# A change to a kernel

A Trainium2 kernel in raw Bass. Each change is traced through the code before it is run; then its result is given, and at the end why.

## The inputs

From the reference program:

~~~python
kernel_name = 'mk_seq_preln_d1_jaxref_r4_f49497'
_drawn_inputs = setup_inputs
def setup_inputs(seed: int=0):
    np.random.seed(seed)
    _w = jnp.asarray
    def _L0_attn_setup():
        import jax, jax.numpy as jnp
        import numpy as np
        D_MODEL = 512
        GN_EPS = 1e-05
        key = jax.random.key(seed)
        ks = jax.random.split(key, 6)
        B, T, D = (4, 512, D_MODEL)
        s = 1.0 / np.sqrt(D)
        return {'x': jax.random.normal(ks[0], (B, T, D), dtype=jnp.float32), 'Wr': jax.random.normal(ks[1], (D, D), dtype=jnp.float32) * s, 'Wk': jax.random.normal(ks[2], (D, D), dtype=jnp.float32) * s, 'Wv': jax.random.normal(ks[3], (D, D), dtype=jnp.float32) * s, 'Wo': jax.random.normal(ks[4], (D, D), dtype=jnp.float32) * s, 'decay': jnp.ones((D,), dtype=jnp.float32) * 0.99, 'gn_weight': jnp.ones((D,), dtype=jnp.float32), 'gn_bias': jnp.zeros((D,), dtype=jnp.float32)}
    _L0_attn_in = _L0_attn_setup()
    def _L0_ffn_setup():
        import jax, jax.numpy as jnp
        import numpy as np
        E = 64
        K = 4
        H = 512
        I = 384
        C = 64
        B, S = (1, 512)
        key = jax.random.key(seed)
        ks = jax.random.split(key, 8)
        sh = 1.0 / np.sqrt(H).astype(np.float32)
        si = 1.0 / np.sqrt(I).astype(np.float32)
        return {'x': jax.random.normal(ks[0], (B, S, H), jnp.float32), 'w_router': jax.random.normal(ks[1], (E, H), jnp.float32) * sh, 'w_gate': jax.random.normal(ks[2], (E, H, I), jnp.float32) * sh, 'w_up': jax.random.normal(ks[3], (E, H, I), jnp.float32) * sh, 'w_down': jax.random.normal(ks[4], (E, I, H), jnp.float32) * si, 'w_sh_gate': jax.random.normal(ks[5], (H, I), jnp.float32) * sh, 'w_sh_up': jax.random.normal(ks[6], (H, I), jnp.float32) * sh, 'w_sh_down': jax.random.normal(ks[7], (I, H), jnp.float32) * si}
    _L0_ffn_in = _L0_ffn_setup()
    _d = {'L0_attn_x': _L0_attn_in['x'], 'L0_attn_Wr': _L0_attn_in['Wr'], 'L0_attn_Wk': _L0_attn_in['Wk'], 'L0_attn_Wv': _L0_attn_in['Wv'], 'L0_attn_Wo': _L0_attn_in['Wo'], 'L0_attn_decay': _L0_attn_in['decay'], 'L0_attn_gn_weight': _L0_attn_in['gn_weight'], 'L0_attn_gn_bias': _L0_attn_in['gn_bias'], 'L0_ffn_w_router': _L0_ffn_in['w_router'], 'L0_ffn_w_gate': _L0_ffn_in['w_gate'], 'L0_ffn_w_up': _L0_ffn_in['w_up'], 'L0_ffn_w_down': _L0_ffn_in['w_down'], 'L0_ffn_w_sh_gate': _L0_ffn_in['w_sh_gate'], 'L0_ffn_w_sh_up': _L0_ffn_in['w_sh_up'], 'L0_ffn_w_sh_down': _L0_ffn_in['w_sh_down']}
    _x0 = _d['L0_attn_x']
    _d['L0_attn_x'] = jax.random.normal(jax.random.fold_in(jax.random.key(seed), 1), (2, 1024, 512), dtype=_x0.dtype)
    del _x0
    return _d
def setup_inputs(seed=0):
    import zlib
    import numpy as np
    out = dict(_drawn_inputs(seed))
    spreads = {'L0_attn_decay': (0.9900000095367432, 0.2),
     'L0_attn_gn_weight': (1.0, 0.2),
     'L0_attn_gn_bias': (0.0, 0.1)}
    factors = {}
    for name, (base, spread) in spreads.items():
        noise = np.random.default_rng([zlib.crc32(name.encode()), seed]).standard_normal(out[name].shape)
        drawn = base * np.exp(spread * noise) if base else spread * noise
        out[name] = jnp.asarray(drawn.astype(out[name].dtype))
    for name, factor in factors.items():
        out[name] = (out[name] * factor).astype(out[name].dtype)
    return out
~~~

## The kernel

This version passes the check below. Parts that the changes do not touch are left out, as marked.

~~~python
import math
from contextlib import ExitStack
import concourse.bass as bass
from concourse import mybir
F32 = mybir.dt.float32
F32R = mybir.dt.float32r
U32 = mybir.dt.uint32
I32 = mybir.dt.int32
BF16 = mybir.dt.bfloat16
F16 = mybir.dt.float16
ALU = mybir.AluOpType
ACT = mybir.ActivationFunctionType
AX = mybir.AxisListType
P = 128
SEQS, T, D = 2, 1024, 512
TOKENS = SEQS * T
KC = D // P
TILES = T // P
HALF = 512
STEPS = KC * T // HALF
E, TOPK, I, C = 64, 4, 384, 64
# ... lines 22 to 40 left out
def moe_block(nc, x, wr, wk, wv, wo, decay, gn_w, gn_b, w_router, w_gate, w_up, w_down,
# ... lines 42 to 45 left out
    with ExitStack() as ctx:
        def sem(name):
            return ctx.enter_context(nc.semaphore(name))
        def sem2(name):
            return [sem(f"{name}{u}") for u in range(2)]
        bank = [ctx.enter_context(nc.psum_tensor(f"bank{i}", [P, 512], F32)) for i in range(8)]
        ps_r, ps_k, ps_v, ps_t = bank[0:2], bank[2:4], bank[4:6], bank[6:8]
        ps_y, ps_l, ps_mean = [ps_r[0], ps_v[0], ps_r[1], ps_v[1]], ps_k, ps_k[1]
        ps_g, ps_u, ps_xt, ps_ht, ps_d = bank[0:2], bank[2:4], bank[4], bank[5], bank[6:8]
# ... lines 55 to 60 left out
        def tile(name, shape, dt=F32, at=None):
            size = 4
            for n in shape[1:]:
                size *= n
            return nc.alloc_sbuf_tensor_at(name, shape, dt, offset=room((size + 31) // 32 * 32) if at is None else at)
# ... lines 66 to 117 left out
        xwT_ring = [tile(f"xwT{i}", [P, KC, P], at=a) for i, a in enumerate((rx_at, rx_at + 2048, vx_at, vx_at + 2048))]
        xwT_late = [tile(f"xwT_late{i}", [P, KC, P], at=(wo_at + 4 * ROW * 4, wo_at + 2 * ROW * 4, wo_at + 2 * ROW * 4 + 2048, st_at)[i]) for i in range(4)]
        xwT = [xwT_ring[n % 2] for n in range(TILES)] + xwT_ring + xwT_late
        stats = tile("stats", [P, 6])
        mv = [tile(f"mv{u}", [P, 2]) for u in range(4)]
        var_eps = [tile(f"var_eps{u}", [P, 1]) for u in range(4)]
        rstd = [tile(f"rstd{u}", [P, 1]) for u in range(4)]
        neg_mean = [tile(f"neg_mean{u}", [P, 1]) for u in range(4)]
        shift = [tile(f"shift{u}", [P, 1]) for u in range(4)]
        gstats = tile("gstats", [P, STEPS, 6])
        gmv = tile("gmv", [P, 2])
        gtmp = tile("gtmp", [P, 4])
        grstd, grow = tile("grstd", [P, 1]), tile("grow", [P, 1])
        logits_at = room(TILES * (E + 4) * 4)
        logits = tile("logits", [P, TILES, E + 4], at=logits_at)
        top8 = tile("top8", [P, TILES, 8])
        pick8 = tile("pick8", [P, TILES, 8])
# ... lines 135 to 140 stand in the diff
        slots = tile("slots", [E, C], at=xin_at + 512)
        bump = tile("bump", [E, C], at=xin_at + 768)
        tok2 = tile("tok2", [E, 2, C], at=xin_at)
        tok_half = tile("tok_half", [E, C], F16, at=xin_at + 1024)
        pair_idx = tile("pair_idx", [P, E // 2], U32)
        pair_tok = tile("pair_tok", [P, E // 2])
        midx = [[tile(f"midx{r}{u}", [P, 1], U32) for u in range(2)] for r in range(3)]
        twice = tile("twice", [P, 1])
        also, first_idx = tile("also", [P, 1]), tile("first_idx", [P, 1])
        wcol = [[tile(f"wcol{r}{u}", [P, 1]) for u in range(2)] for r in range(3)]
        arena_end = top[0]
        top[0] = xhi_at
        sh_sb = tile("sh_sb", [P, 3, W])
        xT = tile("xT", [P, KC, P], at=xn_at + 2048)
        xS = tile("xS", [P, 2, KC, P], at=wo_at + 4 * ROW * 4 + W * 4)
        assert 4 * ROW * 4 + W * 4 + 2 * 2048 <= 2 * KC * D * 4 + 2 * D * 4
# ... lines 157 to 228 left out
        def need(eng, s, v):
            if v > 0:
                eng.wait_ge(s, v)
# ... lines 232 to 247 left out
        xhi_ready, xlo_ready = sem("xhi_ready"), sem("xlo_ready")
        r_ready, k_ready, v_ready = sem("r_ready"), sem("k_ready"), sem("v_ready")
        sig_done, vcopy_done = sem("sig_done"), sem("vcopy_done")
        rscaled, vscaled = sem("rscaled"), sem("vscaled")
        kv_done, out_done = sem("kv_done"), sem("out_done")
        dve_seq = sem("dve_seq")
        pool_seq = sem("pool_seq")
        gpart_ready = sem("gpart_ready")
        gmean_ready = sem("gmean_ready")
        stat_done = sem("stat_done")
        outhi_done, outlo_done = sem("outhi_done"), sem("outlo_done")
        row_ready = sem("row_ready")
        xrow_done = sem("xrow_done")
        y_ready = sem("y_ready")
        x2_done, xw_ready = sem("x2_done"), sem("xw_ready")
        xw_turned, xwT_ready = sem("xw_turned"), sem("xwT_ready")
        logit_ready, logit_copied = sem("logit_ready"), sem("logit_copied")
# ... lines 265 to 270 stand in the diff
        mask_turned, keys_made = sem("mask_turned"), sem("keys_made")
        best_ready, best_moved = sem("best_ready"), sem("best_moved")
        across_ready = sem("across_ready")
        tok_ready, tok_turned, idx_ready = sem("tok_ready"), sem("tok_turned"), sem("idx_ready")
        w_full = [[sem(f"w_full{k}_{i}") for i in range(SLOTS + 1)] for k in range(3)]
        xg_full = [sem2(f"xg_full{r}") for r in range(2)]
        xg_turned, xT_ready, wcol_ready = sem2("xg_turned"), sem2("xT_ready"), sem2("wcol_ready")
        xS_full = [sem(f"xS_full{r}") for r in range(2)]
        g_ready, u_ready, sg_ready, gu_ready, gu_turned, guT_ready, d_ready = (
            [sem(f"{n}{u}") for u in range(3)]
            for n in ("g_ready", "u_ready", "sg_ready", "gu_ready", "gu_turned", "guT_ready", "d_ready"))
        y_out, ylow_ready, ym_ready, yS_ready = sem2("y_out"), sem2("ylow_ready"), sem2("ym_ready"), sem("yS_ready")
        half_ready, tok_stored, others_in = sem("half_ready"), sem("tok_stored"), sem("others_in")
        same_ready, midx_ready, m_ready = sem2("same_ready"), sem2("midx_ready"), sem2("m_ready")
        pair_tok_ready = sem("pair_tok_ready")
        added = sem("added")
        def xin_place(n):
# ... lines 288 to 309 left out
        class Steps:
            def __init__(self, eng, s):
                self.eng, self.s, self.base, self.n = eng, s, 0, 0
            def then(self, ins, apart=False):
                self.n += 1
                ins.then_inc(self.s, 1)
                self.eng.wait_ge(self.s, self.base + self.n)
                if apart:
                    self.eng.nop(nofuse=True)
        block = ctx.enter_context(nc.Block())
        @block.sync
        def _(sp):
# ... lines 322 to 392 left out
            sp.wait_ge(row_ready, SEQS)
# ... lines 394 to 398 left out
                sp.wait_ge(xwT_stored[i], turned_stores(i))
            fill_matrix(sp, 2, 2, (1,))
            for i in range(4):
                sp.wait_ge(x2_stored[i], turned_stores(i))
                sp.wait_ge(xw_stored[i], 16 * SEQS * TILES // 4)
            fill_matrix(sp, 3, 0)
            fill_matrix(sp, 3, 1, (1,))
            fill_matrix(sp, 3, 2, (1,))
            sp.wait_ge(half_ready, 1)
            sp.dma_start(tok_dram[:, :], tok_half[:, :]).then_inc(tok_stored, 16)
            sp.wait_ge(tok_stored, 16)
            for i, (p, n) in enumerate(((0, 16), (16, 8), (24, 8))):
                for e in range(2):
                    q = p + PAIRS * (1 - e)
                    sp.dma_start(other_tok[i][e * C:(e + 1) * C, :],
                                 tok_dram[q:q + n, :].rearrange("p c -> (p c)").partition_broadcast(C)).then_inc(others_in, 16)
            for e in range(2):
# ... lines 416 to 421 stand in the diff
            for p in range(4, 2 * GROUPS):
                for k in range(2):
                    load_matrix(p, k)
                if p > 4:
                    load_down(p - 1)
            load_down(2 * GROUPS - 1)
            sp.wait_ge(added, landed(GROUPS - 1, 1))
        @block.gpsimd
        def _(pool):
# ... lines 431 to 436 stand in the diff
                               base=0, pattern=[[-1, P]], channel_multiplier=1).then_inc(ident_steps, 1)
            norms = [0]
            def powers(count):
                for _ in range(count):
                    n = norms[0]
                    pool.wait_ge(var_ready, n + 1)
                    pool.tensor_tensor(rstd[n % 4][:, :], var_eps[n % 4][:, :], minus_half[:, :],
                                       ALU.pow).then_inc(rstd_ready, 1)
                    norms[0] += 1
            powers(1)
            pool.memset(mean_mat[:, :], 1.0 / P)
            pool.memset(ones[:, :], 1.0).then_inc(const_ready, 1)
            powers(3)
            def low(i, c):
                pool.wait_ge(hi_ready[i], c + 1)
                pool.tensor_tensor(w_lo[i][:, c, :, :], outputs(i, c), w_hi[i][:, c, :, :].bitcast(F32),
                                   ALU.subtract).then_inc(lo_ready[i], 1)
# ... lines 454 to 467 left out
                t = slice(h * HALF, (h + 1) * HALF)
                pool.wait_ge(vcopy_done, s + 1)
                if b == 0:
                    pool.wait_ge(inv_made, c + 1)
                pool.tensor_tensor(v_sb[u][:, :], v_sb[u][:, :], inv[:, c, t], ALU.mult).then_inc(vscaled, 1)
                pool.wait_ge(sig_done, s + 1)
                pool.tensor_tensor(r_sb[u][:, :], r_sb[u][:, :], scale[:, c, t], ALU.mult).then_inc(rscaled, 1)
            def out_low(s):
                u, c, h = s % 2, s % KC, s % STEPS // KC
                pool.wait_ge(outhi_done, s + 1)
                pool.tensor_tensor(out_half(1, c, h), by_quarter(r_sb[u][:, :]), out_half(0, c, h).bitcast(F32),
                                   ALU.subtract).then_inc(outlo_done, 1)
            def add_row(n):
                b = n // TILES
                _, full, value = xc_place(n)
                pool.wait_ge(row_ready, b + 1)
# ... lines 484 to 493 stand in the diff
            def shift_x():
                u = norms[0] % 4
                i, turned = divmod(norms[0] - TILES - 2, 2)
                if i >= 2:
                    pool.wait_ge(*((xn_ready, TILES + i) if turned else (xw_ready, i - 1)))
                powers(1)
                pool.wait_ge(rstd_ready, norms[0])
                pool.tensor_tensor(shift[u][:, :], neg_mean[u][:, :], rstd[u][:, :], ALU.mult).then_inc(shift_ready, 1)
            def store_weights(b):
                pool.wait_ge(wgt_ready, b + 1)
                pool.dma_start(xw_dram[b * T:(b + 1) * T, D:ROW].rearrange("(i p) e -> p i e", p=P),
                               wgt[:, :, :]).then_inc(wgt_stored, 16)
            for s in range(STEPS):
                scale_step(s)
                if s == 1:
                    powers(1)
                    pool.memset(logits[:, :, E:], SENTINEL)
                    pool.memset(pick8[:, :, TOPK:], SENTINEL)
# ... lines 512 to 514 left out
                              allow_small_or_imprecise_dtypes=True).then_inc(const_ready, 1)
                if s:
                    out_low(s - 1)
            out_low(STEPS - 1)
            powers(2)
            add_row(0)
            add_row(1)
            for i in range(TILES):
                shift_x()
                if i + 1 < TILES:
                    shift_x()
                if i + 2 < TILES:
                    add_row(i + 2)
            for s in range(STEPS, 2 * STEPS):
                scale_step(s)
                if s > STEPS:
                    out_low(s - 1)
# ... lines 532 to 537 stand in the diff
            powers(1)
            add_row(TILES)
            add_row(TILES + 1)
            for n in range(TILES, 2 * TILES):
                powers(1)
# ... lines 543 to 548 stand in the diff
                need(pool, xg_turned[u], j - 1)
                need(pool, wcol_ready[u], j - 1)
                pool.indirect_dma_start(out=xg[j % 2][u][:, :], out_offset=None, in_=xw_dram[:, :],
                                        in_offset=bass.IndirectOffsetOnAxis(ap=pair_idx[:, 2 * j + u:2 * j + u + 1], axis=0),
                                        ).then_inc(xg_full[j % 2][u], 16)
            def add_pair(j, u, n):
                pool.wait_ge(midx_ready[u], j + 1)
                pool.wait_ge(ym_ready[u], j + 1)
                need(pool, added, n)
                pool.nop(nofuse=True)
                pool.indirect_dma_start(out=out[:, :],
                                        out_offset=bass.IndirectOffsetOnAxis(ap=midx[j % 3][u][:, :], axis=0),
                                        in_=ym[u][:, :], in_offset=None,
                                        bounds_check=TOKENS - 1, oob_is_err=False,
                                        compute_op=ALU.add).then_inc(added, ADD)
            def add_group(j):
                add_pair(j, 0, landed(j - 1, 1) if j else 0)
# ... lines 566 to 569 left out
                for t in batch(j):
                    pool.dma_start(out[t * P:(t + 1) * P, :], yS[:, t % 3, :], accum_op=ALU.add).then_inc(added, ADD)
                add_pair(j, 1, landed(j - 1, 1) if j == GROUPS - 1 else landed(j, 0) + ADD * len(batch(j)))
            for i in range(4):
                pool.wait_ge(xw_stored[i], 16 * SEQS * TILES // 4)
            pool.wait_ge(wgt_stored, 16 * SEQS)
# ... lines 576 to 591 left out
        def _(act):
# ... lines 593 to 598 left out
            def step(s):
                u = s % 2
                act.wait_ge(r_ready, s + 1)
                need(act, outlo_done, s - 1)
                need(act, stat_done, s - 1)
# ... lines 604 to 609 left out
                need(act, kv_done, s - 1)
# ... lines 611 to 652 left out
                act.wait_ge(x2_done, n + 1)
                act.dma_start(out[n * P:(n + 1) * P, :], x2[n][:, :]).then_inc(x2_stored[n % 4], 16)
            def store_normed(n):
                act.wait_ge(xw_ready, n + 1)
                act.dma_start(xw_dram[n * P:(n + 1) * P, 0:D], xw[n][:, :]).then_inc(xw_stored[n % 4], 16)
            def store_late(t):
                act.wait_ge(yS_ready, t + 1)
                act.dma_start(out[(LATE + t) * P:(LATE + t + 1) * P, :], x2[LATE + t][:, :]).then_inc(late_stored, 16)
            def store_turned(n):
                act.wait_ge(xwT_ready, n + 1)
                act.dma_start(xt_dram[n], xwT[n][:, :, :].rearrange("p c t -> p (c t)")).then_inc(xwT_stored[n % 4], 16)
            def take_logits(n):
                act.wait_ge(logit_ready, n + 1)
                if n == TILES:
                    act.wait_ge(mask_ready, 2)
                act.activation(logits[:, n % TILES, 0:E], ps_l[n % 2][:, 0:E], ACT.Copy).then_inc(logit_copied, 1)
# ... lines 669 to 674 stand in the diff
                for c in range(KC):
                    act.activation(wo_hi[:, c, :], raw[3][:, c, :], ACT.Copy, scale=gnw_sb[:, c:c + 1]).then_inc(wo_hi_ready, 1)
            act.dma_start(dec[:, 0, :], decay.rearrange("(c p) -> p c", p=P),
                          allow_slow_non_contiguous=True).then_inc(dec_in, 16)
            act.wait_ge(dec_in, 16)
            act.activation(dec[:, 1, :], dec[:, 0, :], ACT.Sigmoid).then_inc(setup, 1)
            def high(i, c):
                act.wait_ge(raw_in[i], 16)
                act.activation(w_hi[i][:, c, :, :], outputs(i, c), ACT.Copy).then_inc(hi_ready[i], 1)
            act.wait_ge(setup, 2)
            act.activation(dec[:, 3, :], dec[:, 2, :], ACT.Ln).then_inc(setup, 1)
            turned_x(0)
            high(0, 0)
            turned_x(1)
            turned_x(2)
            turned_x(3)
# ... lines 691 to 700 left out
            for c in range(KC):
                act.activation(scale[:, c, :], pos_i[:, :], ACT.Exp, scale=dec[:, 3, c:c + 1]).then_inc(setup, 1)
            act.wait_ge(rows_ready, 1)
            act.activation(row_w[:, :], ps_t[1][:, :], ACT.Copy).then_inc(rows_copied, 1)
            for c in range(KC):
                act.wait_ge(power_ready, c + 1)
                act.activation(inv[:, c, :], inv[:, c, :], ACT.Exp).then_inc(inv_made, 1)
# ... lines 708 to 721 left out
            for i in range(TILES):
                store_residual(i)
                store_normed(i)
                turned_xw(i)
                store_turned(i)
                if i + 1 < TILES:
                    turned_x(TILES + 1 + i)
                    norm_xw(i + 1)
                if i + 2 < TILES:
                    norm_x(TILES + 2 + i, 3 + 2 * i)
                if i:
                    take_logits(i - 1)
            take_logits(TILES - 1)
            for s in range(STEPS, 2 * STEPS):
                step(s)
                if s > STEPS:
# ... lines 738 to 743 stand in the diff
                if n > TILES:
                    take_logits(n - 1)
                store_residual(n)
                store_normed(n)
                store_turned(n)
            for n in range(TILES + 4, 2 * TILES):
                turned_xw(n)
                take_logits(n - 1)
            take_logits(2 * TILES - 1)
# ... lines 753 to 758 stand in the diff
            def turned_tokens(j, u):
                act.wait_ge(xg_turned[u], j + 1)
                need(act, u_ready[1 - u], j + u)
                act.activation(xT[:, :, :], ps_xt[:, :].rearrange("p (c t) -> p c t", c=KC),
                               ACT.Copy).then_inc(xT_ready[u], 1)
            def silu(j, u):
                act.wait_ge(g_ready[u], j + 1)
                need(act, gu_turned[1 - u], j + u)
                act.activation(sg[0][:, :], ps_g[0][:, 0:I], ACT.Silu).then_inc(sg_ready[u], 1)
            def silu_late(t):
                act.wait_ge(g_ready[2], t + 1)
                need(act, gu_turned[2], t)
                act.activation(sg[1][:, :], ps_g[1][:, 0:I], ACT.Silu).then_inc(sg_ready[2], 1)
            def silu_shared(m):
                act.wait_ge(g_ready[2], LEAD + m + 1)
                if m == 0:
                    act.wait_ge(gu_turned[2], LEAD)
                need(act, d_ready[2], LEAD + (2 * m if 2 * m < SHARED - 1 else 2 * m - 1))
# ... lines 777 to 794 left out
            def pair_out(j, u):
                act.wait_ge(d_ready[u], j + 1)
                need(act, m_ready[1 - u], j + u)
# ... lines 798 to 826 left out
            def shared_turn_copy(t):
                act.wait_ge(gu_turned[2], t + 1)
                need(act, d_ready[2], t)
                act.activation(guT[1][:, :, :], ps_xt[:, 0:I].rearrange("p (c t) -> p c t", c=IC),
# ... lines 831 to 845 left out
        def _(dve):
            seq = Steps(dve, dve_seq)
            norms = [0, 0]
            def give_variance(var):
                dve.tensor_scalar(var_eps[norms[0] % 4][:, :], var, LN_EPS, None, ALU.add).then_inc(var_ready, 1)
# ... lines 851 to 855 left out
            def row_stats(src, shifted=False):
                u = norms[0] % 4
                seq.then(dve.bn_stats(stats[:, :], src[:, :]))
                seq.then(dve.bn_aggr(mv[u][:, :], stats[:, :]))
                if shifted:
                    need(dve, shift_ready, norms[0] - TILES - 5)
                    seq.then(dve.tensor_scalar(neg_mean[u][:, :], mv[u][:, 0:1], -1.0, None, ALU.mult))
                give_variance(mv[u][:, 1:2])
            def normalise(src, dst):
                u = norms[1] % 4
                r = take_power()
                return dve.tensor_scalar(dst[:, :], src[:, :], mv[u][:, 0:1], r[:, :], ALU.subtract, ALU.mult)
# ... lines 868 to 875 left out
            def x_low(n):
# ... lines 877 to 879 left out
                dve.tensor_tensor(tile_part(x_lo, n), x_bank(n)[:, :].rearrange("p (c t) -> p c t", c=KC),
                                  tile_part(x_hi, n).bitcast(F32), ALU.subtract).then_inc(xlo_ready, 1)
            def step(s):
# ... lines 883 to 887 left out
                seq.then(dve.tensor_tensor_scan(state[u][:, :], ones[:, :].to_broadcast([P, HALF]), kv[:, :],
                                                0.0 if h == 0 else carry[:, c:c + 1], ALU.mult, ALU.add))
                if h == 0:
                    seq.then(dve.tensor_copy(carry[:, c:c + 1], state[u][:, HALF - 1:HALF]))
# ... lines 892 to 899 left out
            def partition_variance(b):
                dve.wait_ge(gmean_ready, 2 * b + 1)
                dve.wait_ge(gpart_ready, 2 * b + 1)
                seq.then(dve.tensor_copy(gtmp[:, 0:1], ps_mean[:, 0:1]))
                seq.then(dve.tensor_tensor(gtmp[:, 1:2], gmv[:, 0:1], gtmp[:, 0:1], ALU.subtract))
                dve.scalar_tensor_tensor(out=gtmp[:, 2:3], in0=gtmp[:, 1:2], scalar=gtmp[:, 1:2], in1=gmv[:, 1:2],
                                         op0=ALU.mult, op1=ALU.add).then_inc(gpart_ready, 1)
# ... lines 907 to 909 left out
            def sequence_row(b):
                seq.then(dve.tensor_copy(grstd[:, :], take_power()[:, :]))
                seq.then(dve.tensor_tensor(grow[:, :], gtmp[:, 0:1], grstd[:, :], ALU.mult))
                if b == 0:
                    dve.wait_ge(rows_copied, 2)
                seq.then(dve.tensor_scalar(row[:, :], row_w[:, :], grow[:, :], None, ALU.mult))
                dve.tensor_tensor(row[:, :], row_b[:, :], row[:, :], ALU.subtract).then_inc(row_ready, 1)
            def residual(n):
                dve.wait_ge(y_ready, n + 1)
                dve.wait_ge(xrow_done, n + 1)
                dve.scalar_tensor_tensor(out=x2[n][:, :], in0=ps_y[n % 4][:, :], scalar=grstd[:, :], in1=x2[n][:, :],
                                         op0=ALU.mult, op1=ALU.add).then_inc(x2_done, 1)
                dve.wait_ge(x2_done, n + 1)
                row_stats(x2[n], shifted=n < TILES)
            def second_norm(n):
                normalise(x2[n], xw[n]).then_inc(xw_ready, 1)
            def pick(b, h):
                tiles = slice(h * TILES // 2, (h + 1) * TILES // 2)
                dve.wait_ge(logit_copied, b * TILES + tiles.stop)
                for i in range(tiles.start, tiles.stop):
# ... lines 930 to 935 stand in the diff
                dve.tensor_tensor(wgt[:, tiles, :], logits[:, tiles, 0:E],
                                  top8[:, tiles, 0:1].to_broadcast([P, TILES // 2, E]), ALU.subtract).then_inc(diff_ready, 1)
                dve.wait_ge(diff_ready, 2 * b + h + 1)
                for i in range(tiles.start, tiles.stop):
                    dve.match_replace(logits[:, i, :], pick8[:, i, :], logits[:, i, :], TAKEN).then_inc(dve_seq, 1)
                    seq.n += 1
                dve.wait_ge(dve_seq, seq.n)
                dve.tensor_scalar(mask[:, tiles, :], logits[:, tiles, 0:E], TAKEN, None, ALU.is_equal).then_inc(mask_ready, 1)
                seq.then(dve.memset(logits[:, tiles, E:], SENTINEL))
            def make_keys(b):
                dve.wait_ge(mask_turned, 2 * (b + 1))
                dve.scalar_tensor_tensor(out=key[:, 0:HALF], in0=ps_t[0][:, :], scalar=MEMBER, in1=ramp[:, :],
                                         op0=ALU.mult, op1=ALU.add).then_inc(keys_made, 1)
                dve.wait_ge(keys_made, b + 1)
            def best_rounds(b, rounds):
                keys = key[:, 0:HALF + b * C]
                for k in rounds:
                    found = best[:, 8 * k:8 * k + 8] if b else key[:, HALF + 8 * k:HALF + 8 * k + 8]
                    if b and k == C // 8 - 1:
                        dve.max(found, keys).then_inc(best_ready, 1)
                        dve.wait_ge(best_ready, 1)
                        break
# ... lines 958 to 967 stand in the diff
            dve.tensor_scalar(dec[:, 2, :], dec[:, 1, :], 1e-7, None, ALU.max).then_inc(setup, 1)
            for n in range(1, 4):
                x_stats(n)
                x_norm(n - 1)
            x_norm(3)
            for n in range(4):
                x_low(n)
            for c in range(KC):
                dve.wait_ge(hi_ready[1], c + 1)
                dve.tensor_tensor(w_lo[1][:, c, :, :], outputs(1, c), w_hi[1][:, c, :, :].bitcast(F32),
                                  ALU.subtract).then_inc(lo_ready[1], 1)
            dve.wait_ge(setup, 3)
            seq.then(dve.tensor_scalar(dec[:, 4, :], dec[:, 3, :], -1.0, None, ALU.mult))
            def exponents(c):
                dve.tensor_scalar(inv[:, c, :], pos_i[:, :], dec[:, 4, c:c + 1], MOST,
                                  ALU.mult, ALU.min).then_inc(power_ready, 1)
# ... lines 984 to 994 left out
            for s in range(STEPS):
                if s in (3, 4):
                    for c in (2 * s - 6, 2 * s - 5):
                        dve.wait_ge(wo_hi_ready, c + 1)
                        dve.scalar_tensor_tensor(out=wo_lo[:, c, :], in0=raw[3][:, c, :], scalar=gnw_sb[:, c:c + 1],
                                                 in1=wo_hi[:, c, :].bitcast(F32), op0=ALU.mult,
                                                 op1=ALU.subtract).then_inc(wo_lo_ready, 1)
# ... lines 1002 to 1019 left out
            for i in range(TILES):
                norms[1] += 1
                if i + 1 < TILES:
                    norms[1] += 1
                    residual(i + 1)
                    if i + 2 < TILES:
                        x_stats(TILES + 2 + i)
                if i + 1 < TILES:
                    x_low(TILES + 1 + i)
            dve.wait_ge(const_ready, 3)
            seq.then(dve.tensor_scalar(ramp[E:P, :], ramp[E:P, :], -float(HALF), None, ALU.add))
            for s in range(STEPS, 2 * STEPS):
                step(s)
                if s == STEPS:
                    pick(0, 0)
                    pick(0, 1)
                elif s == STEPS + 2:
# ... lines 1037 to 1043 stand in the diff
                elif s == STEPS + 5:
                    seq.then(dve.tensor_scalar(ramp[:, :], ramp[:, :], -float(T), None, ALU.add))
            partition_mean(1)
            partition_variance(1)
            sequence_variance(1)
            sequence_row(1)
            def gated(j, u):
                dve.wait_ge(sg_ready[u], j + 1)
                dve.wait_ge(u_ready[u], j + 1)
                need(dve, gu_turned[1 - u], j + u)
                dve.tensor_tensor(sg[0][:, :], sg[0][:, :], ps_u[0][:, 0:I], ALU.mult).then_inc(gu_ready[u], 1)
            def turn_copy(j, u):
                dve.wait_ge(gu_turned[u], j + 1)
                need(dve, d_ready[1 - u], j + u)
                dve.tensor_copy(guT[0][:, :, :], ps_ht[:, 0:I].rearrange("p (c t) -> p c t", c=IC)).then_inc(guT_ready[u], 1)
            def gated_late(t):
                dve.wait_ge(sg_ready[2], t + 1)
                dve.wait_ge(u_ready[2], t + 1)
                need(dve, gu_turned[2], t)
                dve.tensor_tensor(sg[1][:, :], sg[1][:, :], ps_u[1][:, 0:I], ALU.mult).then_inc(gu_ready[2], 1)
            def gated_shared(m):
                dve.wait_ge(sg_ready[2], LEAD + m + 1)
                dve.wait_ge(u_ready[2], LEAD + m + 1)
                if 2 * m == SHARED - 1:
                    ins = dve.tensor_tensor(sg[1][:, :], sg[1][:, :], ps_u[1][:, 0:I], ALU.mult)
                else:
                    for t in (2 * m, 2 * m + 1):
                        for bank_part, c in banks_of(t):
                            ins = dve.tensor_tensor(rows_of[t % 2][:, c, :], rows_of[t % 2][:, c, :], bank_part, ALU.mult)
                ins.then_inc(gu_ready[2], 1)
            residual(TILES)
            for n in range(TILES, 2 * TILES):
                if n + 1 < 2 * TILES:
                    residual(n + 1)
                second_norm(n)
            pick(1, 0)
# ... lines 1080 to 1086 stand in the diff
            dve.wait_ge(xw_stored[0], 16 * SEQS * TILES // 4)
            dve.wait_ge(best_moved, 1)
            seq.then(dve.tensor_tensor(slots[:, :], best[0:E, :], ps_u[0][0:E, C - 1::-1], ALU.max))
            seq.then(dve.tensor_scalar(bump[:, :], slots[:, :], MEMBER, MEMBER, ALU.is_ge, ALU.mult))
            seq.then(dve.tensor_tensor(slots[:, :], slots[:, :], bump[:, :], ALU.subtract))
            for h in range(2):
                dve.tensor_scalar(tok2[:, h, :], slots[:, :], -1.0, float(TOKENS), ALU.mult, ALU.add).then_inc(tok_ready, 1)
            dve.tensor_scalar(tok_half[:, :], slots[:, :], -1.0, float(TOKENS), ALU.mult, ALU.add).then_inc(half_ready, 1)
            dve.wait_ge(tok_turned, 1)
            dve.tensor_copy(pair_idx[0:C, :], ps_g[0][0:C, 0:PAIRS]).then_inc(idx_ready, 1)
            dve.tensor_copy(pair_idx[C:P, :], ps_g[0][C:P, PAIRS:E]).then_inc(idx_ready, 1)
            dve.tensor_copy(pair_tok[0:C, :], ps_g[0][0:C, 0:PAIRS]).then_inc(pair_tok_ready, 1)
            dve.tensor_copy(pair_tok[C:P, :], ps_g[0][C:P, PAIRS:E]).then_inc(pair_tok_ready, 1)
            dve.memset(twice[:, :], 0.0).then_inc(pair_tok_ready, 1)
            dve.wait_ge(pair_tok_ready, 3)
            def shared_residual(t):
                dve.wait_ge(d_ready[2], t + 1)
                dve.tensor_tensor(x2[LATE + t][:, :], ps_d[1][:, :], x2[LATE + t][:, :], ALU.add).then_inc(yS_ready, 1)
# ... lines 1105 to 1107 left out
            dve.wait_ge(xw_stored[1], 16 * SEQS * TILES // 4)
            for u in range(2):
                seq.then(dve.tensor_copy(same[u][:, :], ident[:, :]))
# ... lines 1111 to 1116 left out
            def same_tokens(j, u):
# ... lines 1118 to 1121 left out
                if p == PAIRS - 1:
                    dve.tensor_scalar(across[:, :], last_tok[:, :], pair_tok[:, p - 1:p], None, ALU.is_equal).then_inc(across_ready, 1)
                    dve.wait_ge(across_ready, 1)
                    seq.then(dve.tensor_reduce(also[:, :], across[:, :], AX.X, ALU.max))
                    dve.scalar_tensor_tensor(out=midx[j % 3][0][:, :], in0=also[:, :], scalar=float(TOKENS), in1=first_idx[:, :],
                                             op0=ALU.mult, op1=ALU.add).then_inc(midx_ready[0], 1)
# ... lines 1128 to 1130 left out
                seq.then(dve.tensor_reduce(twice[C:P, :], same[u][C:P, 0:C].bitcast(F32), AX.X, ALU.max))
                if p == PAIRS - 2:
                    seq.then(dve.scalar_tensor_tensor(out=first_idx[:, :], in0=twice[:, :], scalar=float(TOKENS),
                                                      in1=tok, op0=ALU.mult, op1=ALU.add))
                else:
                    dve.scalar_tensor_tensor(out=midx[j % 3][u][:, :], in0=twice[:, :], scalar=float(TOKENS),
                                             in1=tok, op0=ALU.mult, op1=ALU.add).then_inc(midx_ready[u], 1)
            def low_part(j, u):
                dve.wait_ge(y_out[u], j + 1)
                need(dve, m_ready[1 - u], j + u)
                dve.wait_ge(wcol_ready[u], j + 1)
                dve.scalar_tensor_tensor(out=y_low[:, :], in0=pair_bank(j, u)[:, :], scalar=wcol[j % 3][u][:, :],
                                         in1=y[:, :].bitcast(F32), op0=ALU.mult, op1=ALU.subtract).then_inc(ylow_ready[u], 1)
# ... lines 1144 to 1176 left out
        def _(pe):
# ... lines 1178 to 1186 left out
            def output_rows():
                pe.wait_ge(vectors_in, 16 * 2)
                pe.wait_ge(raw_in[3], 16)
                for ps, vector in ((ps_t[1], gnw_sb), (ps_k[1], gnb_sb)):
                    for c in range(KC):
                        ins = pe.matmul(ps[:, :], vector[:, c:c + 1].to_broadcast([P, P]), raw[3][:, c, :],
                                        start=(c == 0), stop=(c == KC - 1))
                    ins.then_inc(rows_ready, 1)
            def first_of_second(i, half):
                if half == 0:
                    pe.wait_ge(xlo_ready, TILES + TILES // 2)
                    pe.wait_ge(x2_done, KC + 1 + i)
                    need(pe, (sig_done, vcopy_done)[i], STEPS - 1)
# ... lines 1200 to 1209 left out
            def step(s):
# ... lines 1211 to 1220 left out
                for i, (ps, free, ready) in enumerate(((ps_r, sig_done, r_ready), (ps_v, vcopy_done, v_ready),
# ... lines 1222 to 1228 left out
                    need(pe, free, s - 1)
# ... lines 1230 to 1286 left out
            def turn_masks(b, h):
# ... lines 1288 to 1290 left out
                pe.wait_ge(mask_ready, 2 * b + h + 1)
# ... lines 1292 to 1354 left out
            def late_product(t, w, chunks=range(KC)):
                ps, ready = ((ps_g[1], g_ready[2]), (ps_u[1], u_ready[2]))[w]
                need(pe, (sg_ready, gu_ready)[w][2], t)
                for c in chunks:
                    ins = pe.matmul(ps[:, 0:I], xwT[LATE + t][:, c, :], sh_gu[w][:, c, :],
                                    start=(c == 0), stop=(c == KC - 1))
                if c == KC - 1:
                    ins.then_inc(ready, 1)
# ... lines 1363 to 1379 left out
            def turn_late(t, ps):
                pe.wait_ge(gu_ready[2], t + 1)
                need(pe, guT_ready[2], t)
                for c in range(IC):
                    ins = pe.transpose(ps[:, c * P:(c + 1) * P], sg[1][:, c * P:(c + 1) * P], ident[:, :])
                ins.then_inc(gu_turned[2], 1)
            def down_late(t):
                pe.wait_ge(guT_ready[2], t + 1)
                need(pe, yS_ready, t)
                for c in range(IC):
                    ins = pe.matmul(ps_d[1][:, :], guT[1][:, c, :], sh_dn[:, c, :],
                                    start=(c == 0), stop=(c == IC - 1))
                ins.then_inc(d_ready[2], 1)
# ... lines 1393 to 1395 left out
                for c in range(IC):
                    ins = pe.matmul(ps_d[1][:, :], rows_of[t % 2][:, c, :], sh_dn[:, c, :],
                                    start=(c == 0), stop=(c == IC - 1))
                ins.then_inc(d_ready[2], 1)
            def turn_tokens(j, u):
                pe.wait_ge(xg_full[j % 2][u], 16 * (j // 2 + 1))
                need(pe, xT_ready[1 - u], j + u)
                for c in range(KC):
                    ins = pe.transpose(ps_xt[:, c * P:(c + 1) * P], chunk(xg[j % 2][u][:, 0:D], c), ident[:, :])
                ins.then_inc(xg_turned[u], 1)
            turn_masks(1, 0)
            pe.wait_ge(sh_full, 16 * 3)
            late_product(0, 0, range(2))
            turn_masks(1, 1)
            late_product(0, 0, range(2, KC))
            late_product(0, 1)
            late_product(1, 0)
# ... lines 1413 to 1426 stand in the diff
                pe.wait_ge(same_ready[u], j + 1)
                if in_parts(j, u):
                    pe.wait_ge(ylow_ready[u], sum(in_parts(i, u) for i in range(j + 1)))
                    pe.matmul(pair_bank(j, u)[:, :], same[u][:, :], y[:, :], start=True, stop=False)
                    pe.matmul(pair_bank(j, u)[:, :], same[u][:, :], y_low[:, :], start=False, stop=True).then_inc(m_ready[u], 1)
                else:
                    pe.wait_ge(y_out[u], j + 1)
                    pe.matmul(pair_bank(j, u)[:, :], same[u][:, :].bitcast(F32), y_whole[:, :],
                              start=True, stop=True).then_inc(m_ready[u], 1)
            def merge_last():
                pe.wait_ge(across_ready, 1)
                pe.wait_ge(ym_ready[0], GROUPS)
                pe.matmul(ps_d[0][:, :], across[:, :], y_whole[:, :], start=True, stop=False)
                pe.wait_ge(same_ready[1], GROUPS)
                pe.wait_ge(y_out[1], GROUPS)
                pe.matmul(ps_d[0][:, :], same[1][:, :].bitcast(F32), y_last[:, :], start=False, stop=True).then_inc(m_ready[1], 1)
            def weights_in(p, k):
                pe.wait_ge(w_full[k][place(p, k)], FILL * (uses(p, k) + 1))
            def gate_and_up(j, u):
                pe.wait_ge(xT_ready[u], j + 1)
                for k, (ps, ready) in enumerate(((ps_g[0], g_ready[u]), (ps_u[0], u_ready[u]))):
                    weights_in(2 * j + u, k)
                    need(pe, (sg_ready, gu_ready)[k][1 - u], j + u)
# ... lines 1450 to 1454 left out
            def turn_gated(j, u):
                pe.wait_ge(gu_ready[u], j + 1)
                need(pe, guT_ready[1 - u], j + u)
# ... lines 1458 to 1460 left out
            def down_pair(j, u):
# ... lines 1462 to 1465 left out
                else:
                    need(pe, ym_ready[1 - u], j + u)
# ... lines 1468 to 1472 left out
            def group(j):
# ... lines 1474 to 1480 left out
                if first:
                    down_late(TAIL - 1)
# ... lines 1483 to 1532 left out
~~~

## The check

Each version is built for the chip and then run in the instruction-level simulator with its race detector on. The run must end, and the outputs must be finite and agree with the reference within bounds. A version can fail by a data race, a semaphore race, a deadlock, NaN or inf, wrong values, a read of memory that it has not written, or a refusal by the build. The simulator fills memory that was never written with NaN and refuses most reads of bytes that still belong to an earlier tile.

## Change 1, to the kernel above

~~~diff
--- before.py
+++ after.py
@@ -135,6 +135,7 @@
         mask = tile("mask", [P, TILES, E], BF16, at=xn_at)
         wgt = tile("wgt", [P, TILES, E], at=xn_at + 2048)
         wsum = tile("wsum", [P, TILES, 1])
+        chosen, halves, minus_one = tile("chosen", [P, TILES, TOPK]), tile("halves", [P, TILES, 2]), tile("minus_one", [P, TILES, 1])
         key_at = room((HALF + C) * 4)
         key = tile("key", [P, HALF + C], at=key_at)
         best = tile("best", [P, C])
@@ -265,6 +266,7 @@
         x2_stored, xw_stored, xwT_stored = ([sem(f"{n}{i}") for i in range(4)] for n in ("x2_stored", "xw_stored", "xwT_stored"))
         mask_ready, diff_ready, wgt_ready = sem("mask_ready"), sem("diff_ready"), sem("wgt_ready")
         exp_done = sem("exp_done")
+        chosen_ready, chosen_exp = sem("chosen_ready"), sem("chosen_exp")
         wgt_stored = sem("wgt_stored")
         late_stored = sem("late_stored")
         masked, sums_ready = sem("masked"), sem("sums_ready")
@@ -416,6 +418,7 @@
                 sp.dma_start(last_tok[:, e * C:(e + 1) * C],
                              tok_dram[PAIRS * (e + 1) - 1, :].partition_broadcast(P)).then_inc(others_in, 16)
             sp.wait_ge(tok_turned, 1)
+            sp.wait_ge(masked, SEQS)
             fill_matrix(sp, 3, 1, (0,))
             sp.wait_ge(u_ready[2], LEAD)
             fill_matrix(sp, 3, 2, (0,))
@@ -431,6 +434,7 @@
             seq = Steps(pool, pool_seq)
             pool.iota(pos_i[:, :], pattern=[[1, T]], base=0, channel_multiplier=0).then_inc(const_ready, 1)
             pool.memset(minus_half[:, :], -0.5)
+            pool.memset(minus_one[:, :, :], -1.0)
             pool.memset(ident[:, :], 0.0).then_inc(ident_steps, 1)
             pool.wait_ge(ident_steps, 1)
             pool.affine_select(out=ident[:, :], in_=ident[:, :], compare_op=ALU.not_equal, fill=1.0,
@@ -484,10 +488,18 @@
                 pool.wait_ge(full, value)
                 pool.tensor_tensor(x2[n][:, :], x2[n][:, :], row[:, :], ALU.add).then_inc(xrow_done, 1)
             def mask_weights(b):
+                pool.wait_ge(mask_ready, 2 * (b + 1))
+                pool.tensor_tensor(chosen[:, :, :], pick8[:, :, 0:TOPK], pick8[:, :, 0:1].to_broadcast([P, TILES, TOPK]),
+                                   ALU.subtract).then_inc(chosen_ready, 1)
                 pool.wait_ge(exp_done, b + 1)
-                pool.wait_ge(mask_ready, 2 * (b + 1))
                 pool.tensor_tensor(wgt[:, :, :], wgt[:, :, :], mask[:, :, :], ALU.mult).then_inc(masked, 1)
+            def sum_weights(b):
+                pool.wait_ge(chosen_exp, b + 1)
+                seq.then(pool.tensor_tensor(halves[:, :, :], chosen[:, :, 0:2], chosen[:, :, 2:4], ALU.add))
+                seq.then(pool.tensor_tensor(wsum[:, :, :], halves[:, :, 0:1], halves[:, :, 1:2], ALU.add))
+                pool.tensor_tensor(wsum[:, :, :], wsum[:, :, :], minus_one[:, :, :], ALU.pow).then_inc(sums_ready, 1)
             def scale_weights(b):
+                pool.wait_ge(masked, b + 1)
                 pool.wait_ge(sums_ready, b + 1)
                 pool.tensor_tensor(wgt[:, :, :], wgt[:, :, :], wsum[:, :, :].to_broadcast([P, TILES, E]),
                                    ALU.mult).then_inc(wgt_ready, 1)
@@ -532,6 +544,7 @@
                 if s == STEPS + 2:
                     mask_weights(0)
                 if s == STEPS + 4:
+                    sum_weights(0)
                     scale_weights(0)
                     store_weights(0)
             out_low(2 * STEPS - 1)
@@ -543,6 +556,7 @@
                 if n + 2 < 2 * TILES:
                     add_row(n + 2)
             mask_weights(1)
+            sum_weights(1)
             scale_weights(1)
             store_weights(1)
             def gather(j, u):
@@ -669,6 +683,9 @@
             def exponentials(b):
                 act.wait_ge(diff_ready, 2 * (b + 1))
                 act.activation(wgt[:, :, :], wgt[:, :, :], ACT.Exp).then_inc(exp_done, 1)
+            def chosen_exponentials(b):
+                act.wait_ge(chosen_ready, b + 1)
+                act.activation(chosen[:, :, :], chosen[:, :, :], ACT.Exp).then_inc(chosen_exp, 1)
             def output_weights():
                 act.wait_ge(vectors_in, 16 * 2)
                 act.wait_ge(raw_in[3], 16)
@@ -738,6 +755,8 @@
                     out_high(s - 1)
                 if s == STEPS + 1:
                     exponentials(0)
+                if s == STEPS + 3:
+                    chosen_exponentials(0)
             out_high(2 * STEPS - 1)
             for n in range(TILES, TILES + 4):
                 turned_xw(n)
@@ -753,6 +772,7 @@
             for n in range(TILES + 4, 2 * TILES):
                 store_normed(n)
             exponentials(1)
+            chosen_exponentials(1)
             for n in range(TILES + 4, LATE):
                 store_residual(n)
                 store_turned(n)
@@ -930,6 +950,7 @@
                     dve.max(top8[:, i, :], logits[:, i, 0:E]).then_inc(dve_seq, 1)
                     seq.n += 1
                 dve.wait_ge(dve_seq, seq.n)
+                need(dve, chosen_ready, b)
                 seq.then(dve.tensor_copy(pick8[:, tiles, 0:TOPK], top8[:, tiles, 0:TOPK]))
                 dve.wait_ge(xn_turned, 2 * TILES)
                 need(dve, wgt_stored, 16 * b)
@@ -958,10 +979,6 @@
                     seq.then(dve.max(found, keys))
                     if k < C // 8 - 1:
                         seq.then(dve.match_replace(keys, found, keys, -1.0))
-            def weight_sums(b):
-                dve.wait_ge(masked, b + 1)
-                seq.then(dve.tensor_reduce(wsum[:, :, 0], wgt[:, :, :], AX.X, ALU.add))
-                dve.reciprocal(wsum[:, :, :], wsum[:, :, :]).then_inc(sums_ready, 1)
             dve.wait_ge(ident_steps, 1)
             x_stats(0)
             dve.wait_ge(setup, 1)
@@ -1037,7 +1054,6 @@
                     make_keys(0)
                     best_rounds(0, range(2))
                 elif s == STEPS + 3:
-                    weight_sums(0)
                     best_rounds(0, range(2, 5))
                 elif s == STEPS + 4:
                     best_rounds(0, range(5, 8))
@@ -1080,7 +1096,6 @@
             pick(1, 1)
             make_keys(1)
             best_rounds(1, range(2))
-            weight_sums(1)
             gated_late(0)
             best_rounds(1, range(2, 8))
             gated_late(1)
@@ -1413,14 +1428,15 @@
             turn_late(0, ps_xt)
             late_product(1, 1)
             down_late(0)
-            late_product(2, 0)
+            late_product(2, 0, range(2))
             move_best()
-            turn_late(1, ps_xt)
+            late_product(2, 0, range(2, KC))
             pe.wait_ge(tok_ready, 2)
             pe.transpose(ps_g[0][:, 0:E], tok2[:, :, :].rearrange("e a s -> e (a s)"), ident[0:E, 0:E]).then_inc(tok_turned, 1)
+            turn_late(1, ps_xt)
             late_product(2, 1)
+            down_late(1)
             turn_late(2, ps_xt)
-            down_late(1)
             pe.wait_ge(idx_ready, 2)
             pe.wait_ge(pair_tok_ready, 3)
             def merge_pair(j, u):
~~~

### Trace

1. Hunks in order.
- Tiles: `chosen` [P,8,4], `halves` [P,8,2] and `minus_one` [P,8,1] are added ahead of `key`.
- Semaphores: `chosen_ready` and `chosen_exp` are added.
- Sync: `sp.wait_ge(masked, SEQS)` comes before `fill_matrix(sp, 3, 1, (0,))`.
- Pool: memset of `minus_one`. `mask_weights` gains a subtraction from `pick8`, `sum_weights` is new, and `scale_weights` gains a wait on `masked`.
- Act: `chosen_exponentials` runs at `STEPS + 3` and after `exponentials(1)`.
- DVE: `need(dve, chosen_ready, b)` is added before the `pick8` copy. `weight_sums` and both its calls go.
- PE: `late_product(2, 0)` is split around `move_best()`, `turn_late(1, ps_xt)` moves behind the `tok2` transpose, and `down_late(1)` moves before `turn_late(2, ps_xt)`.

2. Space. The rows are 8·4·4 = 128, 8·2·4 = 64 and 8·4 = 32 bytes, 224 in all, each a multiple of 32. The arena total is left out and cannot be formed. The growth is small.

3. `minus_one`. Only the pool writes it, with no increment of its own. The next memset carries `ident_steps`, and the pool waits for `ident_steps` 1. Does that cover the earlier memset? Each Q7 core takes its own 16 partitions instruction by instruction, and completion needs all cores, so the second memset's completion follows the first on every core. The reader `ALU.pow` uses the same partitions, many waits later. It cannot be unwritten there.

4. Is `pick8` written before the pool reads it? For b=0 the copies in `pick(0,0)` and `pick(0,1)` are waited on through `seq.then`, and `mask_ready` reaches 2 afterwards. The pool waits for `mask_ready` 2·1 = 2. For b=1 it waits for 4. Columns 0:4 of all eight tiles are then filled. Against overwriting, `pick(1,0)` runs `need(dve, chosen_ready, 1)` before its copy, and that increment sits on the pool's read. `pick(1,1)` repeats the wait. For b=0 the need is 0 and no earlier reader exists.

5. `chosen` across three hands. The pool writes it (`chosen_ready` b+1), Act waits b+1 and applies Exp in place (`chosen_exp` b+1), and the pool waits b+1 and reads it. At b=1 the pool rewrites `chosen`. It had already waited for `chosen_exp` 1, and its own reading of b=0 went through `seq.then`. Act cannot start b=1 before `chosen_ready` 2. Both counters have one incrementing engine and values 1, 2.

6. The sum. `halves` = columns 0:2 plus 2:4, then `halves` 0 plus 1 gives `wsum` [P,8,1]. Both additions are followed by waits, and the in-place pow waits for nothing further because the second `then` already waited. `scale_weights` waits for `sums_ready` b+1 before reading. When b=1 writes `wsum`, the read of b=0 has completed, since `store_weights(0)` waits for `wgt_ready` 1.

7. Is the value right? `max` delivers the largest eight, and the first entry serves already as the maximum in `wgt`'s subtraction from `top8[:, tiles, 0:1]`. The chosen four therefore give exp(l−max), the same terms that survive the mask. Their sum lies in 1..4, and pow −1 is its reciprocal, finite. Equal logits at the boundary would mark the mask by `match_replace`, four entries, so the sum agrees there too. The pool already runs `ALU.pow` for `rstd`, all operands are SBUF, and the shapes match.

8. Sequence 0, does anything block? The pool at s = STEPS+2 waits for `mask_ready` 2 (DVE at s = STEPS) and `exp_done` 1 (Act at STEPS+1). Act at STEPS+3, after `out_high(STEPS+2)`, waits for `chosen_ready` 1, which the pool gives after `out_low(STEPS+1)`, needing only Act's earlier work. The pool at STEPS+4 waits for `chosen_exp` 1, issued by Act in STEPS+3. No cycle.

9. Sequence 1. Act blocks in `chosen_exponentials(1)` until `chosen_ready` 2. That needs `mask_ready` 4, and DVE reaches it just after `diff_ready` 4, with only `match_replace` steps between. The pool's last `add_row` and `powers` depend on DVE's finished residuals and norms. `exponentials(1)` precedes, so `exp_done` 2 is met. Sync's new wait for `masked` 2 thus ends as well, and no pool wait in that path asks for a late fill.

10. What went with `weight_sums`? DVE's `wait_ge(masked, b+1)` ordered later DVE work after the pool's reading of `mask` and writing of `wgt`. For b=0 the next writers are in `pick(1,·)`. They wait for `wgt_stored` 16, which follows `wgt_ready` and `masked` 1. For b=1, `xT` shares `wgt`'s 2048 bytes at `xn_at + 2048`. Its first write waits for `xg_turned`, hence for a gather issued after the pool's `wait_ge(wgt_stored, 16 * SEQS)`. That closes independently of DVE.

11. The bytes of `mask` at `xn_at`: Sync's fill used to inherit `masked` 2 through `tok_turned`, and the added wait restores this. The `other_tok` and `last_tok` loads, after `half_ready`, lost the same inheritance and stand before the new wait. Their addresses, and those of `guT`, `same` and `sg`, are left out, so no overlap with `mask` is shown. This remains the open risk.

12. PE order. `late_product(2, 0, range(2))` opens a group in `ps_g[1]` with start at c=0, and c=2,3 continue without start. Between them stands `move_best`, whose result is read from `ps_u[0]`, another bank, so no bits of `ps_g[1]` are cleared. The `tok2` transpose goes to `ps_g[0]` after the group.

13. Can `turn_late(1)` after the wait on `tok_ready` 2 lock? DVE goes from `gated_late(1)` straight to `xw_stored[0]` and `best_moved`, then `slots`, `tok2`. `gated_late(1)` needs `gu_turned[2]` 1 and `u_ready[2]` 2, both issued before. `xw_stored[0]` comes from Act stores issued before `exponentials(1)`. Nothing there waits for `gu_turned[2]` 2. `ps_xt` is safe: `turn_late(1)` still needs `guT_ready[2]` 1.

14. `down_late(1)` before `turn_late(2)`: it waits for `guT_ready[2]` 2, which `turn_late(2)` itself demanded, and `yS_ready` 1, from `shared_residual(0)` after `d_ready[2]` 1. The call order on DVE is left out. `gated_late(2)`, if it comes first, needs `late_product(2, 1)` (already issued) and `silu_late(2)` with `gu_turned[2]` 2, available too. A DVE placement of `shared_residual(0)` behind a wait on PE work issued after `down_late(1)` would lock, and nothing printed shows one.

15. Weighing. Every new buffer has an ordered chain, and the arithmetic equals the old sum. The riskiest new access is the pool's read of `pick8` against DVE's next copy, closed by `need(dve, chosen_ready, b)`. Left open are the hidden addresses once ordered by the removed `masked` wait, a possible race, and less so the unseen DVE order. The forecast is a pass.

Verdict before the run: it passes the check (chance of passing: 80 in 100).

### Result

The version passed the check.

## Why change 1 passed

A near version failed with a data race:

~~~text
RaceCondition: Single-core race (core 0)
WRITE(extra10_196) without proper synchronization with prior op READ(mask_144) which is Pool instruction #146, but this WRITE is only synchronized with Pool instructions through #145. The current op is SDMA packets on HWDGE queue of SP (qSPDynamicHW) engines 0,1,2,3,4,5,6,7,8,9,10,11,12,13,14,15 (#71 on engine 0).
Prior Instruction I-907 :  PL TensorTensor wait:S[exp_done]>=2 out=[dt.float32@wgt_145_set:[[512, 128], [1, 512]]] in=[dt.float32@wgt_145_set:[[512, 128], [1, 512]], dt.bfloat16@mask_144_set:[[512, 128], [1, 512]]] op=AluOpType.mult  update:S[masked]++1
[cut]
~~~

From that version to this one:

~~~diff
--- before.py
+++ after.py
@@ -419,4 +419,5 @@
                              tok_dram[PAIRS * (e + 1) - 1, :].partition_broadcast(P)).then_inc(others_in, 16)
             sp.wait_ge(tok_turned, 1)
+            sp.wait_ge(masked, SEQS)
             fill_matrix(sp, 3, 1, (0,))
             sp.wait_ge(u_ready[2], LEAD)
~~~

The easiest place to break was the 1024 bytes of `mask` at `xn_at`, which a late SP weight fill reuses. In the old kernel `weight_sums(1)` made DVE execute `dve.wait_ge(masked, b + 1)` before `tok2`. SP's wait for `tok_turned`, reached through `tok_ready`, therefore also covered the Pool multiply that reads `mask`.

The change moves the sum to Pool and Act and deletes that DVE wait. After that, `tok_turned` says nothing about the Pool multiply. The added `sp.wait_ge(masked, SEQS)` restores the order: its value 2 is reached only when the second multiply, which carries `.then_inc(masked, 1)`, has completed.

The near version differs only by this line. Its message names WRITE(extra10_196) on SP's HWDGE queue against READ(mask_144), Pool instruction #146. I-907 waits `exp_done`>=2, so it is the b=1 multiply, and SP was ordered only through #145. The write is likely issued by `fill_matrix(sp, 3, 1, (0,))`, since its address lines are left out.

The rule comes from the message and the code: a DMA that overwrites bytes needs a wait chain from their last reader when that reader is a compute instruction on another engine.

`chosen` is ordered by `chosen_ready` and `chosen_exp` and `wsum` by `sums_ready`, together with the `seq.then` waits, and DVE's `need(dve, chosen_ready, b)` guards `pick8`.

On a chip. No chip run of this version is shown, and a pass in the simulator leaves that open.

The trace in hindsight. The forecast was right. Step 11 decided it: it saw that `masked` 2 used to reach Sync through `tok_turned` and that the added wait restores this, which the near version's race confirms. The last step ranked the `pick8` read as riskiest; it passed with its wait in place, and no run shown removes that wait. Step 2's arena total, step 9's Pool waits, step 10's later gather calls, step 11's addresses and step 14's DVE order rested on left-out lines. The result settles the open doubts: the build found room, the run ended with `down_late(1)` moved forward, and the detector found no race from the `other_tok` and `last_tok` loads, although they stand before the new wait.

To carry over. When work moves to another engine and its old wait is deleted, list every later writer, DMA fills included, that was ordered after a reader only through that wait, and check that each has a wait of its own before it reuses the bytes.
